# A change to a kernel

A Trainium2 kernel in raw Bass. Each change is traced through the code before it is run; then its result is given, and at the end why.

## The inputs

From the reference program:

~~~python
kernel_name = 'mk_prb_d1_jaxref_r4_e54384'
_drawn_inputs = setup_inputs
def setup_inputs(seed: int=0):
    np.random.seed(seed)
    _w = jnp.asarray
    def _L0_attn_setup():
        import jax, jax.numpy as jnp
        import numpy as np
        NUM_HEADS = 16
        ROPE_BASE = 10000.0
        def _rotate_half(x):
            xr = x.reshape(*x.shape[:-1], -1, 2)
            x1, x2 = (xr[..., 0], xr[..., 1])
            return jnp.stack((-x2, x1), axis=-1).reshape(x.shape)
        def _rope(x):
            hd = x.shape[-1]
            n = x.shape[-2]
            inv_freq = 1.0 / ROPE_BASE ** (jnp.arange(0, hd, 2, dtype=jnp.float32) / hd)
            freqs = jnp.outer(jnp.arange(n, dtype=jnp.float32), inv_freq)
            freqs = jnp.repeat(freqs, 2, axis=-1)
            return x * jnp.cos(freqs) + _rotate_half(x) * jnp.sin(freqs)
        key = jax.random.key(seed)
        k0, k1, k2 = jax.random.split(key, 3)
        B, N, D = (2, 512, 256)
        X = jax.random.normal(k0, (B, N, D), jnp.float32)
        Wqkv = jax.random.normal(k1, (D, 3 * D), jnp.float32) * D ** (-0.5)
        Wout = jax.random.normal(k2, (D, D), jnp.float32) * D ** (-0.5)
        bout = jnp.zeros((D,), jnp.float32)
        return {'X': X, 'Wqkv': Wqkv, 'Wout': Wout, 'bout': bout}
    _L0_attn_in = _L0_attn_setup()
    def _L0_ffn_setup():
        import jax, jax.numpy as jnp
        import numpy as np
        NUM_TRUE = 8
        NUM_NULL = 2
        NUM_EXPERTS = NUM_TRUE + NUM_NULL
        TOP_K = 2
        key = jax.random.key(seed)
        k0, k1, k2 = jax.random.split(key, 3)
        B, S, D = (4, 512, 256)
        inputs = jax.random.normal(k0, (B, S, D), dtype=jnp.float32)
        gate_w = jax.random.normal(k1, (NUM_EXPERTS, D), dtype=jnp.float32) * 0.02
        gate_b = jnp.zeros((NUM_EXPERTS,), dtype=jnp.float32)
        expert_w = jax.random.normal(k2, (NUM_TRUE, D, D), dtype=jnp.float32) * 0.02
        expert_b = jnp.zeros((NUM_TRUE, D), dtype=jnp.float32)
        return {'inputs': inputs, 'gate_w': gate_w, 'gate_b': gate_b, 'expert_w': expert_w, 'expert_b': expert_b}
    _L0_ffn_in = _L0_ffn_setup()
    _d = {'L0_attn_X': _L0_attn_in['X'], 'L0_attn_Wqkv': _L0_attn_in['Wqkv'], 'L0_attn_Wout': _L0_attn_in['Wout'], 'L0_attn_bout': _L0_attn_in['bout'], 'L0_ffn_gate_w': _L0_ffn_in['gate_w'], 'L0_ffn_gate_b': _L0_ffn_in['gate_b'], 'L0_ffn_expert_w': _L0_ffn_in['expert_w'], 'L0_ffn_expert_b': _L0_ffn_in['expert_b']}
    _x0 = _d['L0_attn_X']
    _d['L0_attn_X'] = jax.random.normal(jax.random.fold_in(jax.random.key(seed), 1), (2, 2048, 256), dtype=_x0.dtype)
    del _x0
    return _d
def setup_inputs(seed=0):
    import zlib
    import numpy as np
    out = dict(_drawn_inputs(seed))
    spreads = {'L0_attn_bout': (0.0, 0.1), 'L0_ffn_gate_b': (0.0, 0.1), 'L0_ffn_expert_b': (0.0, 0.1)}
    factors = {}
    for name, (base, spread) in spreads.items():
        noise = np.random.default_rng([zlib.crc32(name.encode()), seed]).standard_normal(out[name].shape)
        drawn = base * np.exp(spread * noise) if base else spread * noise
        out[name] = jnp.asarray(drawn.astype(out[name].dtype))
    for name, factor in factors.items():
        out[name] = (out[name] * factor).astype(out[name].dtype)
    return out
~~~

## The kernel

This version passes the check below. Parts that the changes do not touch are left out, as marked.

~~~python
from contextlib import ExitStack
import numpy as np
import concourse.bass as bass
from concourse import mybir
ALU = mybir.AluOpType
ACT = mybir.ActivationFunctionType
AX = mybir.AxisListType
F32 = mybir.dt.float32
# ... lines 9 to 14 stand in the diff
EXPERTS, GATES = 8, 10
EPS = 1e-5
SCALE = HD ** -0.5
# ... lines 18 to 20 left out
CH = 512
CT = CH // P
CHUNKS = N // CH
QKT = 2 * D // P
HG = 4
# ... lines 26 to 34 stand in the diff
def project(nc, x, wqk, wvg, we, be, bout, gb, cos, sin, qk_s, v_s, acc):
    with ExitStack() as ctx:
        sb = lambda n, s, d=F32: ctx.enter_context(nc.sbuf_tensor(n, s, d))
        sems = []
        def sem(n):
            sems.append(ctx.enter_context(nc.semaphore(n)))
# ... lines 41 to 84 left out
        cs = [sb(f"cs{i}", [P, CT, EXPERTS]) for i in range(2)]
        c9T = sb("c9T", [EXPERTS + 1, CH])
# ... lines 87 to 93 stand in the diff
        psB = ctx.enter_context(nc.psum_tensor("psB", [P, D], F32))
        x_in = [ctx.enter_context(nc.semaphore(f"x_in{i}")) for i in range(3)]
# ... lines 96 to 98 left out
        const = sem("const")
# ... lines 100 to 119 left out
        qk_ok = sem("qk_ok")
        each = lambda n: [sem(f"{n}{k}") for k in range(QKT)]
# ... lines 122 to 129 stand in the diff
        moe_read = [sem(f"moe_read{i}") for i in range(4)]
        cT_ps = sem("cT_ps")
# ... lines 132 to 135 left out
        carrier = sem("carrier")
        norm_step = sem("norm_step")
# ... lines 138 to 144 stand in the diff
        NB = B
        block = ctx.enter_context(nc.Block())
        @block.sync
        def _(sp):
# ... lines 149 to 152 left out
            def load_trig(j):
                sp.dma_start(trig[:, 0, :], cos[:, bass.ds(j * CH, CH)]).then_inc(trig_in, 16)
                sp.dma_start(trig[:, 1, :], sin[:, bass.ds(j * CH, CH)]).then_inc(trig_in, 16)
# ... lines 156 to 168 left out
            def stores(s, j, b, before_last):
                sp.wait_ge(vg_ok, ONE + s * CT + CT)
# ... lines 171 to 174 left out
                for k in range(QKT):
                    if k == 1 and b == 1 and before_last:
                        for q in range(QKT):
                            sp.wait_ge(rope_ok[q], ONE + s + 1)
                            sp.wait_ge(sum_ok[q], ONE + s + 1)
                        sp.sem_inc(carrier, 1)
# ... lines 181 to 190 stand in the diff
            for b in range(NB):
                stores(2 * (CHUNKS - 1) + b, CHUNKS - 1, b, False)
            for b in range(2):
                sp.wait_ge(v_stored[b], ONE + 16 * (HEADS // HG) * CHUNKS)
            for k in range(QKT):
                sp.wait_ge(part_stored[k], ONE + 16 * STORES * NB * CHUNKS)
        @block.gpsimd
        def _(pool):
# ... lines 199 to 211 left out
            for b in range(NB):
                nc.gpsimd.memset(vst[b][:, :, :, :], 1.0).then_inc(const, 1)
                nc.gpsimd.memset(c9[b][:, :, :], 1.0).then_inc(const, 1)
            def body(j):
                pool.wait_ge(trig_in, ONE + 32 * j + 32)
                for b in range(NB):
                    s = 2 * j + b
                    def rotate(k):
                        pool.wait_ge(rope_ok[k], ONE + s + 1)
                        step(nc.gpsimd.tensor_tensor(swp[k][:, :], swp[k][:, :], trig[:, 1, :], ALU.mult))
                        pool.wait_ge(pool_step, ONE + 1 + QKT * s + k + 1)
                        nc.gpsimd.tensor_tensor(rot[k][:, :], rot[k][:, :], swp[k][:, :], ALU.add
# ... lines 224 to 247 stand in the diff
        def _(act):
            def deviation(s):
                act.wait_ge(stats, ONE + s + 1)
                nc.scalar.activation(std[:, :], mv[:, :, 1], ACT.Sqrt, bias=eps[:, :]).then_inc(std_ok, 1)
            def copy_xT(s, b):
                for k in range(KC):
                    act.wait_ge(xT_ps, ONE + KC * s + k + 1)
                    nc.scalar.copy(xnT[b][:, k, :], psT[:, k, :]).then_inc(xT_ok, 1)
# ... lines 256 to 260 left out
            def copy_v(s, j, b, first=False):
                act.wait_ge(v_stored[b], ONE + 16 * (HEADS // HG) * j)
                for t in range(CT):
                    act.wait_ge(vg_ps, ONE + CT * s + t + 1)
                    unscaled(vst[b][:, t, :, 0:HD], psT[:, t % 2, 0:D].rearrange("p (h d) -> p h d", d=HD), OF_V,
                             first).then_inc(vcol, 1)
                    unscaled(lg[b][:, t, :], psT[:, t % 2, D:D + GATES], OF_G, first).then_inc(vg_ok, 1)
                act.wait_ge(gate_in, ONE + s + 1)
                nc.scalar.activation(ge[:, :, :], gl[:, :, :], ACT.Exp).then_inc(gate_e, 1)
            def copy_q(s, k, first=False):
                act.wait_ge(qk_ps, ONE + QKT * s + k + 1)
                act.wait_ge(rope_ok[(k - 2) % QKT], ONE + s + k // 2)
                unscaled(qs[k % 2][:, :], psQ[:, :], OF_QK, first).then_inc(qk_ok, 1)
            def high(s, k):
# ... lines 275 to 283 stand in the diff
            act.wait_ge(const, ONE + 1)
            deviation(0)
            copy_xT(0, 0)
            deviation(1)
            act.wait_ge(const, ONE + 7)
# ... lines 289 to 292 left out
            for e in range(EXPERTS):
                if e == EXPERTS // 2:
                    copy_q(0, 2, True)
                high_w(wp, we_sb, slice(e * D, (e + 1) * D), OF_E)
# ... lines 297 to 307 stand in the diff
                    if last and b == 1:
                        continue
# ... lines 310 to 314 left out
                    copy_q(s + 1, 1)
                    high(s + 1, 0)
# ... lines 317 to 328 stand in the diff
        @block.vector
        def _(dve):
            def tile_of(j, b, t):
                return acc[:, bass.ds(j * CT + b * TT + t, 1), :].rearrange("p o d -> p (o d)")
            def norm_a(s, j, b):
                base = (CT + 1) * s
# ... lines 335 to 407 left out
            GA, GB = 2, 21
# ... lines 409 to 651 left out
def attend(nc, qk_s, v_s, wout, identf, wo, on):
    with ExitStack() as ctx:
        sb = lambda n, s, d=F32: ctx.enter_context(nc.sbuf_tensor(n, s, d))
        sems = []
        def sem(n):
            sems.append(ctx.enter_context(nc.semaphore(n)))
# ... lines 658 to 675 stand in the diff
        psS = ctx.enter_context(nc.psum_tensor("psS", [P, SB, CH], F32))
        psP = ctx.enter_context(nc.psum_tensor("psP", [P, 2, 2 * CH], F32))
        psO = ctx.enter_context(nc.psum_tensor("psO", [P, CH], F32))
        q_in = each("q_in", 2)
        k_in = each("k_in", 2)
        v_in = pair("v_in")
        m_in = each("m_in", CHUNKS)
        const = sem("const_b")
        blank = ctx.enter_context(nc.semaphore("blank"))
        one_rows = sem("one_rows")
        s_ps = sem("s_ps")
        s_read = [sem(f"s_read{i}") for i in range(SB)]
# ... lines 688 to 691 left out
        item_ps = pair("item_ps")
        item_ok = pair("item_ok")
        m_step = sem("m_step")
        carrier = sem("carrier_b")
        pool_b = sem("pool_b")
        wo_in = sem("wo_in")
        WALK = (3, 2, 0, 1)
# ... lines 699 to 702 left out
        units = [(c, kt) for c in WALK for kt in tiles(c)]
        NU = len(units)
        diag = [kt - CT * c if kt >= CT * c else None for c, kt in units]
        q0s = [0 if d is None else d * P for d in diag]
        ends = [u for u in range(NU) if u == NU - 1 or units[u + 1][0] != units[u][0]]
# ... lines 708 to 724 stand in the diff
            seq = []
            for ahead, c in chunks:
                its = of_chunk(ahead, c)
                if carried is not None:
                    its.insert(LATER, ("m",) + carried)
                seq += its
                carried = (ahead, c)
# ... lines 732 to 737 stand in the diff
                queue.append(("m", 0, 1))
            LAT = 200
            inf = float("inf")
            order = []
            t, act, dve, pool = 0.0, 0.0, 0.0, 0.0
# ... lines 743 to 761 stand in the diff
            for it in queue:
                if it[0] == "q":
                    last_q[it[1], it[2] // CT] = it
            while ns < scores or nv < NU or queue or outs or acts:
                while acts:
                    kind, u = acts[0][:2]
                    if kind == "e":
# ... lines 769 to 775 stand in the diff
                                pool = max(pool, act + LAT) + 700
                                mask_end[u] = pool
# ... lines 778 to 787 left out
                slot = n % 2
                item, item_at = None, inf
                if outs and (copied[outs[0]] + LAT <= max(t, slot_free[slot]) or not queue):
                    item, item_at = ("o", 0, units[outs[0]][0]), max(slot_free[slot], copied[outs[0]] + LAT)
                elif queue and (len(queue) > KEPT or nv == NU):
                    item = queue[0]
                    item_at = slot_free[slot]
                    if item[0] == "m":
                        item_at = max(item_at, parts_at[item[1:]] + LAT)
                s_at = pv_at = inf
# ... lines 798 to 810 stand in the diff
                        pv_at = max(pv_at, copied.get(nv - 1, inf) + LAT)
                t = max(t, min(item_at, s_at, pv_at))
                early = item_cost > (AHEAD + unit_cost / unit_total) * item_total
# ... lines 814 to 823 stand in the diff
                    dve = max(dve, t + LAT) + work
                    slot_free[slot] = dve + LAT
# ... lines 826 to 849 stand in the diff
        lists = {more: [x for x in orders[more] if is_item(x)] for more in orders}
# ... lines 851 to 857 left out
            return NI // 2 * g + (NF + n) // 2
# ... lines 859 to 880 stand in the diff
            def load(g, r, half):
                load_q(g, r, half)
                load_k(g, r, half)
# ... lines 884 to 895 stand in the diff
            store_m(n % 2, n // 2, 0, 0, 3)
            load(1, 1, 1)
            load(1, 1, 0)
            sp.dma_start(wo[:, :, :], wout.rearrange("(k p) n -> p k n", p=P)).then_inc(wo_in, 16)
            def body(j, last):
                for r in range(2):
                    g = 2 * j + r
                    more = not (last and r == 1)
                    n = 0
                    for x in orders[more]:
                        if x[0] == "m":
                            store_m(slot_of(n), uses(g, n), M_TURN[x[1:]], r ^ x[1], x[2])
                        elif x[0] == "pv" and x[1] in ends and units[x[1]][0] in FREED and not last:
                            u = x[1]
                            sp.wait_ge(pv_ok[u % 2], ONE + PER_SLOT * g + u // 2 + 1)
                            sp.sem_inc(carrier, 1)
# ... lines 912 to 915 left out
            body(GROUPS // 2 - 1, True)
            sp.wait_ge(wo_in, ONE + 16)
        @block.gpsimd
# ... lines 919 to 933 stand in the diff
                    for u, (c, kt) in enumerate(units):
                        if diag[u] is not None:
                            for h in range(HG):
                                n = u * HG + h
                                pool.wait_ge(s_read[n % SB], ONE + PER_BANK[n % SB] * g + n // SB + 1)
                            v = probs[u % 2][:, :, q0s[u]:q0s[u] + P]
                            pool.sem_inc(carrier, 1)
                            nc.gpsimd.affine_select(out=v, in_=v, compare_op=ALU.is_ge, fill=0.0, base=0,
                                                    pattern=[[0, HG], [1, P]], channel_multiplier=-1
                                                    ).then_inc(masked, 1)
            with pool.Fori(0, GROUPS // 2) as j:
# ... lines 945 to 955 stand in the diff
                    def copy_out(n):
                        u = ends[n]
                        act.wait_ge(pv_ok[u % 2], ONE + PER_SLOT * g + u // 2 + 1)
                        act.wait_ge(r_ok, ONE + CHUNKS * g + n)
                        nc.scalar.copy(ot[:, :], psO[:, :]).then_inc(o_copied, 1)
                    for u, (c, kt) in enumerate(units):
                        q0 = q0s[u]
                        act.wait_ge(pv_ok[u % 2], ONE + PER_SLOT * g + u // 2)
# ... lines 964 to 970 stand in the diff
                    copy_out(CHUNKS - 1)
            with act.Fori(0, GROUPS // 2) as j:
# ... lines 973 to 1002 stand in the diff
                nc.vector.reciprocal(rs[:, n % 2, :, :], t[:, :, :, HD]).then_inc(r_ok, 1)
                dve.wait_ge(r_ok, ONE + at + 1)
                dst = on[:, bass.ds(j, 1), c * CT:(c + 1) * CT, r * GR:(r + 1) * GR].rearrange("p o t (h w) -> p (o t) h w", h=HG)
                nc.vector.tensor_tensor(dst, t[:, :, :, 0:HD],
                                        rs[:, n % 2, :, :].unsqueeze(3).to_broadcast([P, CT, HG, HD]), ALU.mult
# ... lines 1008 to 1014 stand in the diff
                if item[0] == "m":
                    turned(n % 2, 0)
                    continue
# ... lines 1018 to 1021 left out
            def body(j, last):
                for r in range(2):
                    g = 2 * j + r
                    more = not (last and r == 1)
                    items = lists[more]
                    for n, item in enumerate(items):
                        slot = slot_of(n)
                        dve.wait_ge(item_ps[slot], ONE + uses(g, n) + 1)
                        if item[0] == "q":
                            reduce(item, slot)
                            key = (item[1], item[2] // CT)
                            if not any(x[0] == "q" and (x[1], x[2] // CT) == key for x in items[n + 1:]):
                                parts(4 * g + M_PARTS[key], key[1], [(slot_of(k), uses(g, k)) for k in (n - 1, n)])
# ... lines 1035 to 1047 stand in the diff
            with dve.Fori(0, GROUPS // 2 - 1) as j:
                body(j, False)
# ... lines 1050 to 1105 stand in the diff
                    more = not (last and r == 1)
                    def pv(u):
                        c, kt = units[u]
                        q0, end = q0s[u], u in ends
                        if diag[u] is None:
                            for h in range(HG):
                                n = u * HG + h
                                pe.wait_ge(s_read[n % SB], ONE + PER_BANK[n % SB] * g + n // SB + 1)
                        else:
                            pe.wait_ge(masked, ONE + DG * g + sum(d is not None for d in diag[:u]) + 1)
# ... lines 1116 to 1153 left out
def output(nc, wo, ident, acc, on, out):
    with ExitStack() as ctx:
        sem = lambda n: ctx.enter_context(nc.semaphore(n))
        aT = [ctx.enter_context(nc.sbuf_tensor(f"aT{i}", [P, KC, P], F32)) for i in range(2)]
        psT = ctx.enter_context(nc.psum_tensor("psT_c", [P, 4, CH], F32))
# ... lines 1159 to 1192 left out
        def _(act):
            for t in range(TILES):
# ... lines 1195 to 1197 left out
                nc.scalar.copy(aT[t % 2][:, :, :].rearrange("p k n -> p (k n)"), psT[:, t % 4, 0:D]).then_inc(t_ok, 1)
        @block.vector
        def _(dve):
            for t in range(TILES):
# ... lines 1202 to 1208 stand in the diff
        with nc.sbuf_tensor("on", [P, B * KC, TT, P], F32) as on, nc.sbuf_tensor("wo", [P, KC, D], F32) as wo, \
                nc.sbuf_tensor("identf", [P, P], F32) as identf:
# ... lines 1211 to 1242 left out
~~~

## The check

Each version is built for the chip and then run in the instruction-level simulator with its race detector on. The run must end, and the outputs must be finite and agree with the reference within bounds. A version can fail by a data race, a semaphore race, a deadlock, NaN or inf, wrong values, a read of memory that it has not written, or a refusal by the build. The simulator fills memory that was never written with NaN and refuses most reads of bytes that still belong to an earlier tile.

## Change 1, to the kernel above

~~~diff
--- before.py
+++ after.py
@@ -9,6 +9,7 @@
 BF16 = mybir.dt.bfloat16
 U32 = mybir.dt.uint32
 F16 = mybir.dt.float16
+F32R = mybir.dt.float32r
 P = 128
 B, N, D = 2, 2048, 256
 HEADS, HD = 16, 16
@@ -26,9 +27,12 @@
 GROUPS = B * HEADS // HG
 GR = HG * HD
 VW = 32
-BLOCKS = ((3, 0), (2, 1), (1, 2))
-PR = sum(n for n, _ in BLOCKS) * HD
-MR = 3
+NP = 2
+SIDES = 2
+PAIRS = HG // SIDES
+ROW0 = P // SIDES
+PR = 3 * HD
+MR = 2
 LOW = -3.0e38
 XSCALE = 2.0 ** 11
 ONE = 1
@@ -87,7 +91,7 @@
         odd = [sb(f"odd{i}", [P, D]) for i in range(2)]
         rot = [sb(f"rot{i}", [P, CH]) for i in range(QKT)]
         swp = [sb(f"swp{i}", [P, CH]) for i in range(QKT)]
-        part = [sb(f"part{i}", [P, 3, CH], BF16) for i in range(QKT)]
+        part = [sb(f"part{i}", [P, NP, CH], F32R) for i in range(QKT)]
         psT = ctx.enter_context(nc.psum_tensor("psT", [P, 2, CH], F32))
         psQ = ctx.enter_context(nc.psum_tensor("psQ", [P, CH], F32))
         psM = ctx.enter_context(nc.psum_tensor("psM", [P, 4, CH], F32))
@@ -122,8 +126,6 @@
         rope_ok = each("rope_ok")
         sum_ok = each("sum_ok")
         high_ok = each("high_ok")
-        rest_ok = each("rest_ok")
-        mid_ok = each("mid_ok")
         split_ok = each("split_ok")
         part_stored = each("part_stored")
         moe_ps = sem("moe_ps")
@@ -138,7 +140,7 @@
         gate_step = sem("gate_step")
         sum_step = sem("sum_step")
         pool_step = sem("pool_step")
-        STORES = 3 * P // GR
+        STORES = NP * P // GR
         WS = 5
         QKV_PARTS = ((wqp, wqk_sb, slice(0, 2 * D), OF_QK), (wvp, wvg_sb, slice(0, D), OF_V),
                      (wvp, wvg_sb, slice(D, D + GATES), OF_G))
@@ -181,10 +183,10 @@
                         load_trig(j + 1)
                     sp.wait_ge(split_ok[k], ONE + s + 1)
                     for i in range(P // GR):
-                        for p in range(3):
+                        for p in range(NP):
                             dst = qk_s[k // 2, b * (HEADS // HG) + k % 2 * (P // GR) + i, p, :, bass.ds(j, 1), :, :]
                             sp.dma_start(dst.rearrange("d o h n -> h d (o n)"),
-                                         part[k][i * GR:(i + 1) * GR, p, :]).then_inc(part_stored[k], 16)
+                                         part[k][i * GR:(i + 1) * GR, p, :].bitcast(F32)).then_inc(part_stored[k], 16)
             with sp.Fori(0, CHUNKS - 1) as j:
                 for b in range(NB):
                     stores(2 * j + b, j, b, True)
@@ -224,24 +226,16 @@
                                                 ).then_inc(sum_ok[k], 1)
                     def rest(k):
                         pool.wait_ge(high_ok[k], ONE + s + 1)
-                        nc.gpsimd.tensor_tensor(rot[k][:, :], rot[k][:, :], part[k][:, 0, :], ALU.subtract
-                                                ).then_inc(rest_ok[k], 1)
-                    def third(k):
-                        pool.wait_ge(mid_ok[k], ONE + s + 1)
-                        nc.gpsimd.tensor_tensor(part[k][:, 2, :], rot[k][:, :], part[k][:, 1, :], ALU.subtract
-                                                ).then_inc(split_ok[k], 1)
+                        nc.gpsimd.tensor_tensor(part[k][:, 1, :], rot[k][:, :], part[k][:, 0, :].bitcast(F32),
+                                                ALU.subtract).then_inc(split_ok[k], 1)
                     rotate(0)
                     rotate(1)
                     rest(0)
                     rotate(2)
                     rest(1)
-                    third(0)
                     rotate(3)
                     rest(2)
-                    third(1)
                     rest(3)
-                    third(2)
-                    third(3)
             with pool.Fori(0, CHUNKS) as j:
                 body(j)
         @block.scalar
@@ -275,9 +269,6 @@
                 act.wait_ge(sum_ok[k], ONE + s + 1)
                 act.wait_ge(part_stored[k], ONE + 16 * STORES * s)
                 nc.scalar.copy(part[k][:, 0, :], rot[k][:, :]).then_inc(high_ok[k], 1)
-            def mid(s, k):
-                act.wait_ge(rest_ok[k], ONE + s + 1)
-                nc.scalar.copy(part[k][:, 1, :], rot[k][:, :]).then_inc(mid_ok[k], 1)
             def high_w(parts, whole, cols, of):
                 nc.scalar.activation(parts[:, 0, :, cols], whole[:, :, cols], ACT.Copy, scale=wscale[:, of:of + 1]
                                      ).then_inc(wh_ok, 1)
@@ -297,11 +288,8 @@
             copy_q(0, 3, True)
             for parts, whole, cols, of in QKV_PARTS:
                 high_w(parts, whole, cols, of)
-            high(0, 0)
-            for k in range(1, QKT):
+            for k in range(QKT):
                 high(0, k)
-                mid(0, k - 1)
-            mid(0, QKT - 1)
             def body(j, last):
                 for b in range(NB):
                     s = 2 * j + b
@@ -317,12 +305,8 @@
                     copy_q(s + 1, 2)
                     copy_q(s + 1, 3)
                     high(s + 1, 1)
-                    mid(s + 1, 0)
                     high(s + 1, 2)
-                    mid(s + 1, 1)
                     high(s + 1, 3)
-                    mid(s + 1, 2)
-                    mid(s + 1, 3)
             with act.Fori(0, CHUNKS - 1) as j:
                 body(j, False)
             body(CHUNKS - 1, True)
@@ -658,18 +642,20 @@
             return sems[-1]
         pair = lambda n: [sem(f"{n}{i}") for i in range(2)]
         each = lambda n, m: [[sem(f"{n}{i}{c}") for c in range(m)] for i in range(2)]
-        Qs = [sb(f"Qs{i}", [PR + MR, CHUNKS, HG, CH], BF16) for i in range(2)]
-        Ks = [sb(f"Ks{i}", [PR + MR, CHUNKS, HG, CH], BF16) for i in range(2)]
+        Qs = [sb(f"Qs{i}", [P, CHUNKS, PAIRS, CH], F32R) for i in range(2)]
+        Ks = [sb(f"Ks{i}", [P, CHUNKS, PAIRS, CH], F32R) for i in range(2)]
         Vs = [sb(f"Vs{i}", [P, TT, HG * VW]) for i in range(2)]
         probs = [sb(f"probs{i}", [P, HG, CH]) for i in range(2)]
-        causal = sb("causal", [P, P], BF16)
-        ones = sb("ones", [P, CH], BF16)
+        eye = sb("eye", [P, 2, P], BF16)
+        later = sb("later", [P, 2, P], BF16)
+        ones = sb("ones", [P, CH])
         MQ = HG * CT
-        blk = sb("blk", [P, CHUNKS * MQ, 2])
-        nm = sb("nm", [P, MQ])
-        nmp = sb("nmp", [P, P // MQ, MQ], BF16)
-        nmT = [sb(f"nmT{i}", [MR * MQ, P], BF16) for i in range(2)]
-        identb = sb("identb", [P, P], BF16)
+        KB = CHUNKS
+        blk = sb("blk", [P, CHUNKS * MQ, KB])
+        nm = sb("nm", [P, SIDES, MQ // SIDES])
+        nmp = sb("nmp", [P, P], F32R)
+        MROWS = MR * MQ
+        nmT = [sb(f"nmT{i}", [MROWS, P], F32R) for i in range(2)]
         ot = sb("ot", [P, CH])
         rs = sb("rs", [P, 2, CT, HG])
         SB = 3
@@ -708,17 +694,17 @@
         PER_BANK = [len(range(i, NU * HG, SB)) for i in range(SB)]
         PER_SLOT = NU // 2
         DG = sum(d is not None for d in diag)
-        LOADS = len(BLOCKS)
-        W = 2 * CH
+        LOADS = 2 * SIDES
+        MLOADS = 16 * SIDES
         def of_chunk(ahead, c):
             head, full = [], []
             for qt in range(c * CT, c * CT + CT):
-                k0 = W if qt * P >= W else 0
-                keys = (qt + 1) * P - k0
-                nh = 4 if keys <= W // 4 else 2 if keys <= W // 2 else 1
-                head += [("q", ahead, qt, h, nh, k0, keys, True) for h in range(0, HG, nh)]
-                if k0:
-                    full += [("q", ahead, qt, h, 1, 0, W, False) for h in range(HG)]
+                w = (qt % CT + 1) * P
+                if 2 * w <= CH:
+                    head.append(("q", ahead, qt, 0, PAIRS, c, w, True))
+                else:
+                    head += [("q", ahead, qt, p, 1, c, w, True) for p in range(PAIRS)]
+                full += [("q", ahead, qt, p, 1, kc, CH, False) for kc in range(c) for p in range(PAIRS)]
             return head + full
         LATER = 2
         def with_m(chunks, carried):
@@ -732,6 +718,8 @@
             return seq
         first_items = with_m([(1, 3), (1, 0)], None)
         NF = len(first_items)
+        def columns(item):
+            return item[4] * SIDES * item[6]
         def schedule(more):
             queue = with_m([(0, 2), (0, 1)] + ([(1, 3), (1, 0)] if more else []), (0, 0))
             if not more:
@@ -743,19 +731,19 @@
             slot_free = [300.0, 1200.0]
             parts_at = {(0, 0): 0.0}
             m_at = {3: 0.0, 0: 0.0}
-            s_end, read_end, pv_end, mask_end, copied = {(0, h): 0.0 for h in range(SB)}, {}, {}, {}, {}
+            s_end, read_end, pv_end, mask_end, copied = {(0, h): 0.0 for h in range(SIDES)}, {}, {}, {}, {}
             acts = []
             for u in range(NU):
                 acts += [("e", u, h) for h in range(HG)]
                 if u - 1 in ends:
                     acts.append(("c", u - 1))
             acts.append(("c", NU - 1))
-            ns, nv, n_item = SB, 0, 0
-            scores = NU * HG + (SB if more else 0)
+            ns, nv, n_item = SIDES, 0, 0
+            scores = NU * HG + (SIDES if more else 0)
             outs = []
             AHEAD = 0.04 if more else 0.3
             KEPT = 1 if more else 0
-            item_total = sum(x[4] * x[6] + 70 for x in queue if x[0] == "q")
+            item_total = sum(columns(x) + 70 for x in queue if x[0] == "q")
             unit_total = sum(CH - q + 60 for q in q0s)
             item_cost = unit_cost = 0
             last_q = {}
@@ -769,7 +757,7 @@
                         h = acts[0][2]
                         if (u, h) not in s_end or (u >= 2 and u - 2 not in pv_end):
                             break
-                        act = max(act, s_end[u, h] + LAT, pv_end.get(u - 2, 0.0) + LAT) + (CH - q0s[u]) * 0.833 + 60
+                        act = max(act, s_end[u, h] + LAT, pv_end.get(u - 2, 0.0) + LAT) + (CH - q0s[u]) * 0.833 + 50
                         read_end[u, h] = act
                         if h == HG - 1:
                             if diag[u] is not None:
@@ -798,13 +786,17 @@
                 if ns < scores:
                     u, h = divmod(ns, HG)
                     s_at = 0.0
+                    for k in range(SIDES):
+                        if u == NU:
+                            before = max(n for n in range(NU * HG) if n % SB == h + k)
+                        else:
+                            before = ns + k - SB
+                        if before >= 0:
+                            s_at = max(s_at, read_end.get(divmod(before, HG), inf) + LAT)
                     if u == NU:
-                        before = max(n for n in range(NU * HG) if n % SB == h)
-                        s_at = max(read_end.get(divmod(before, HG), inf) + LAT, m_at.get(-1, inf))
-                    else:
-                        s_at = read_end.get(divmod(ns - SB, HG), inf) + LAT
-                        if units[u][1] == 0:
-                            s_at = max(s_at, m_at.get(units[u][0], inf))
+                        s_at = max(s_at, m_at.get(-1, inf))
+                    elif units[u][1] == 0:
+                        s_at = max(s_at, m_at.get(units[u][0], inf))
                 if nv < NU:
                     pv_at = mask_end.get(nv, inf) + LAT
                     if units[nv][1] == 0 and nv:
@@ -814,10 +806,10 @@
                 starved = s_at <= t and act < t + 300
                 if item_at <= t and not ((early or starved) and min(s_at, pv_at) <= t):
                     if item[0] == "q":
-                        cols = item[4] * item[6]
-                        cost, work = cols * 0.417 + (60 * item[4] if item[7] else 0) + 20, cols * 1.042 + 70
+                        cols = columns(item)
+                        cost, work = item[4] * (item[6] * 0.417 + (115 if item[7] else 0)) + 60, cols * 1.042 + 70
                     elif item[0] == "m":
-                        cost, work = 60, 200
+                        cost, work = 110, 200
                     else:
                         cost, work = 480, 900
                     t += cost
@@ -826,24 +818,25 @@
                     if item[0] == "m":
                         m_at[item[2] if item[1] == 0 else -1] = dve + 2500
                     if item[0] == "q":
-                        item_cost += item[4] * item[6] + 70
+                        item_cost += columns(item) + 70
                         if last_q[item[1], item[2] // CT] is item:
-                            dve += 1000
+                            dve += 600
                             parts_at[item[1], item[2] // CT] = dve
                     outs.pop(0) if item[0] == "o" else queue.pop(0)
                     order.append(item)
                     n_item += 1
                 elif pv_at <= t and not s_at <= t:
-                    t += (CH - q0s[nv]) * 1.75 + 30
+                    t += (CH - q0s[nv]) * 1.667 + 150
                     unit_cost += CH - q0s[nv] + 60
                     pv_end[nv] = t
                     order.append(("pv", nv))
                     nv += 1
                 else:
-                    t += (CH - q0s[ns // HG % NU]) * 0.417 + 5
-                    s_end[divmod(ns, HG)] = t
+                    t += (CH - q0s[ns // HG % NU]) * 0.417 + 30
+                    for k in range(SIDES):
+                        s_end[divmod(ns + k, HG)] = t
                     order.append(("s",) + divmod(ns, HG))
-                    ns += 1
+                    ns += SIDES
             return order
         orders = {more: schedule(more) for more in (True, False)}
         is_item = lambda x: x[0] in "qmo"
@@ -859,22 +852,27 @@
         block = ctx.enter_context(nc.Block())
         @block.sync
         def _(sp):
-            def rows_of(n):
-                first = sum(m for m, _ in BLOCKS[:n]) * HD
-                return slice(first, first + BLOCKS[n][0] * HD)
             HC = CHUNKS // 2
             def load_q(g, r, half):
                 cs = slice(half * HC, (half + 1) * HC)
-                for i, (n, p) in enumerate(BLOCKS):
-                    sp.dma_start(Qs[r][rows_of(i), cs, :, :].rearrange("r c h n -> r (c h n)"),
-                                 qk_s[0, g, 0:n, :, cs, :, :].rearrange("p d c h n -> (p d) (c h n)")
+                for a in range(SIDES):
+                    at, hs = a * ROW0, slice(a * PAIRS, (a + 1) * PAIRS)
+                    sp.dma_start(Qs[r][at:at + HD, cs, :, :].bitcast(F32).rearrange("r c q n -> r c (q n)"),
+                                 qk_s[0, g, 0, :, cs, hs, :].rearrange("d c q n -> d c (q n)")
+                                 ).then_inc(q_in[r][half], 16)
+                    sp.dma_start(Qs[r][at + HD:at + PR, cs, :, :].bitcast(F32).rearrange("r c q n -> r c (q n)"),
+                                 qk_s[0, g, :, :, cs, hs, :].rearrange("p d c q n -> (p d) c (q n)")
                                  ).then_inc(q_in[r][half], 16)
             def load_k(g, r, half):
                 cs = slice(half * HC, (half + 1) * HC)
-                for i, (n, p) in enumerate(BLOCKS):
-                    src = qk_s[1, g, p, :, cs, :, :].rearrange("d c h n -> d (c h n)")
-                    sp.dma_start(Ks[r][rows_of(i), cs, :, :].rearrange("r c h n -> r (c h n)"),
-                                 src.unsqueeze(0).to_broadcast([n, HD, HC * HG * CH])).then_inc(k_in[r][half], 16)
+                for a in range(SIDES):
+                    at, hs = a * ROW0, slice(a * PAIRS, (a + 1) * PAIRS)
+                    sp.dma_start(Ks[r][at:at + 2 * HD, cs, :, :].bitcast(F32).rearrange("r c q n -> r c (q n)"),
+                                 qk_s[1, g, :, :, cs, hs, :].rearrange("p d c q n -> (p d) c (q n)")
+                                 ).then_inc(k_in[r][half], 16)
+                    sp.dma_start(Ks[r][at + 2 * HD:at + PR, cs, :, :].bitcast(F32).rearrange("r c q n -> r c (q n)"),
+                                 qk_s[1, g, 0, :, cs, hs, :].rearrange("d c q n -> d c (q n)")
+                                 ).then_inc(k_in[r][half], 16)
             def load_v(g, r, half):
                 ts = slice(half * HC * CT, (half + 1) * HC * CT)
                 sp.dma_start(Vs[r][:, ts, :], v_s[g, :, ts, :]).then_inc(v_in[r], 16)
@@ -884,12 +882,19 @@
                 load_v(g, r, half)
             def store_m(slot, count, turn, r, c):
                 sp.wait_ge(item_ok[slot], ONE + count + 1)
-                sp.dma_start(Qs[r][PR:PR + MR, c, :, :].rearrange("r h n -> r (h n)"),
-                             nmT[turn % 2][:, :]).then_inc(m_in[r][c], 16)
+                for a in range(SIDES):
+                    sp.dma_start(Qs[r][a * ROW0 + PR:a * ROW0 + PR + MR, c, :, :].bitcast(F32).rearrange("r q n -> r (q n)"),
+                                 nmT[turn % 2][a * MROWS // SIDES:(a + 1) * MROWS // SIDES, :].bitcast(F32)).then_inc(m_in[r][c], 16)
             load_k(0, 0, 1)
             load_q(0, 0, 1)
             load_k(0, 0, 0)
             load_q(0, 0, 0)
+            sp.wait_ge(blank, 3)
+            for r in range(2):
+                for a in range(SIDES):
+                    sp.dma_start(Ks[r][a * ROW0 + PR:a * ROW0 + PR + MR, :, :, :].bitcast(F32).rearrange("r c q n -> r (c q) n"),
+                                 ones[0:MR, :].unsqueeze(1).to_broadcast([MR, CHUNKS * PAIRS, CH])
+                                 ).then_inc(one_rows, 16)
             load_v(0, 0, 0)
             load_v(0, 0, 1)
             n = first_items.index(("m", 1, 3))
@@ -919,15 +924,22 @@
         def _(pool):
             for every in sems:
                 pool.sem_inc(every, ONE)
-            nc.gpsimd.memset(causal[:, :], 0.0).then_inc(pool_b, 1)
-            nc.gpsimd.memset(identb[:, :], 0.0).then_inc(pool_b, 1)
+            nc.gpsimd.memset(eye[:, :, :], 0.0).then_inc(pool_b, 1)
+            nc.gpsimd.memset(later[:, :, :], 0.0).then_inc(pool_b, 1)
             nc.gpsimd.memset(identf[:, :], 0.0).then_inc(pool_b, 1)
             pool.wait_ge(pool_b, ONE + 3)
-            nc.gpsimd.affine_select(out=causal[:, :], in_=causal[:, :], compare_op=ALU.is_ge, fill=LOW, base=0,
+            for a in range(SIDES):
+                rows = slice(a * ROW0, (a + 1) * ROW0)
+                for i in range(2):
+                    pool.wait_ge(const, ONE + 2 * (2 * a + i))
+                    nc.gpsimd.affine_select(out=later[rows, i, :], in_=later[rows, i, :], compare_op=ALU.is_ge, fill=LOW,
+                                            base=i * ROW0, pattern=[[-1, P]], channel_multiplier=1).then_inc(const, 1)
+                    pool.wait_ge(const, ONE + 2 * (2 * a + i) + 1)
+                    nc.gpsimd.affine_select(out=eye[rows, i, :], in_=eye[rows, i, :], compare_op=ALU.not_equal, fill=1.0,
+                                            base=i * ROW0, pattern=[[-1, P]], channel_multiplier=1).then_inc(const, 1)
+            pool.wait_ge(const, ONE + 4 * SIDES)
+            nc.gpsimd.affine_select(out=identf[:, :], in_=identf[:, :], compare_op=ALU.not_equal, fill=1.0, base=0,
                                     pattern=[[-1, P]], channel_multiplier=1).then_inc(const, 1)
-            for eye in (identb, identf):
-                nc.gpsimd.affine_select(out=eye[:, :], in_=eye[:, :], compare_op=ALU.not_equal, fill=1.0, base=0,
-                                        pattern=[[-1, P]], channel_multiplier=1).then_inc(const, 1)
             def body(j):
                 for r in range(2):
                     g = 2 * j + r
@@ -945,11 +957,6 @@
                 body(j)
         @block.scalar
         def _(act):
-            act.wait_ge(blank, 1)
-            for r in range(2):
-                nc.scalar.copy(Ks[r][PR:PR + MR, :, :, :].rearrange("r c h n -> r (c h) n"),
-                               ones[PR:PR + MR, :].unsqueeze(1).to_broadcast([MR, CHUNKS * HG, CH])
-                               ).then_inc(one_rows, 1)
             def body(j):
                 for r in range(2):
                     g = 2 * j + r
@@ -964,7 +971,7 @@
                         for h in range(HG):
                             n = u * HG + h
                             act.wait_ge(s_ps, ONE + NU * HG * g + n + 1)
-                            nc.scalar.activation(probs[u % 2][:, h, q0:CH], psS[:, n % SB, q0:CH], ACT.Exp,
+                            nc.scalar.activation(probs[u % 2][:, h % SIDES * PAIRS + h // SIDES, q0:CH], psS[:, n % SB, q0:CH], ACT.Exp,
                                                  scale=SCALE).then_inc(s_read[n % SB], 1)
                         if u - 1 in ends:
                             copy_out(ends.index(u - 1))
@@ -973,30 +980,31 @@
                 body(j)
         @block.vector
         def _(dve):
-            MS = 5
+            MS = 3
             def parts(turn, c, waits):
                 at = MS * turn
                 for slot, count in waits:
                     dve.wait_ge(item_ok[slot], ONE + count + 1)
-                nc.vector.tensor_reduce(nm[:, :], blk[:, c * MQ:(c + 1) * MQ, :], AX.X, ALU.max, negate=True
+                halves = nmp[:, 0:MROWS].rearrange("p (a i m) -> p a i m", a=SIDES, i=MR)
+                nc.vector.tensor_reduce(nm[:, :, :].rearrange("p a m -> p (a m)"), blk[:, c * MQ:(c + 1) * MQ, :], AX.X,
+                                        ALU.max, negate=True).then_inc(m_step, 1)
+                dve.wait_ge(m_step, ONE + at + 1)
+                nc.vector.tensor_copy(halves[:, :, 0, :], nm[:, :, :]).then_inc(m_step, 1)
+                dve.wait_ge(m_step, ONE + at + 2)
+                nc.vector.tensor_tensor(halves[:, :, 1, :], nm[:, :, :], halves[:, :, 0, :].bitcast(F32), ALU.subtract
                                         ).then_inc(m_step, 1)
-                dve.wait_ge(m_step, ONE + at + 1)
-                nc.vector.tensor_copy(nmp[:, 0, :], nm[:, :]).then_inc(m_step, 1)
-                dve.wait_ge(m_step, ONE + at + 2)
-                nc.vector.tensor_tensor(nm[:, :], nm[:, :], nmp[:, 0, :], ALU.subtract).then_inc(m_step, 1)
-                dve.wait_ge(m_step, ONE + at + 3)
-                nc.vector.tensor_copy(nmp[:, 1, :], nm[:, :]).then_inc(m_step, 1)
-                dve.wait_ge(m_step, ONE + at + 4)
-                nc.vector.tensor_tensor(nmp[:, 2, :], nm[:, :], nmp[:, 1, :], ALU.subtract).then_inc(m_step, 1)
             def reduce(item, slot):
-                _, _, qt, h, nh, k0, keys, last = item
-                row = qt // CT * MQ + h * CT + qt % CT
-                nc.vector.tensor_reduce(blk[:, row:row + (nh - 1) * CT + 1:CT, int(last)],
-                                        psP[:, slot, :].rearrange("p (h n) -> p h n", h=nh)[:, :, 0:keys],
-                                        AX.X, ALU.max).then_inc(item_ok[slot], 1)
+                _, _, qt, p, np_, kc, w, last = item
+                row = qt // CT * MQ + p * CT + qt % CT
+                if np_ == 1:
+                    out = blk[:, row:row + MQ // SIDES + 1:MQ // SIDES, kc]
+                    src = psP[:, slot, :].rearrange("p (a n) -> p a n", a=SIDES)[:, :, 0:w]
+                else:
+                    out = blk[:, row:row + (HG - 1) * CT + 1:CT, kc]
+                    src = psP[:, slot, :].rearrange("p (a q n) -> p (a q) n", a=SIDES, q=PAIRS)[:, :, 0:w]
+                nc.vector.tensor_reduce(out, src, AX.X, ALU.max).then_inc(item_ok[slot], 1)
             def turned(slot, turn):
-                nc.vector.tensor_copy(nmT[turn % 2][:, :], psP[0:MR * MQ, slot, :].bitcast(BF16)[:, 0:P]
-                                      ).then_inc(item_ok[slot], 1)
+                nc.vector.tensor_copy(nmT[turn % 2][:, :], psP[0:MROWS, slot, 0:P]).then_inc(item_ok[slot], 1)
             def normalise(j, r, n, c, slot):
                 at = CHUNKS * (2 * j + r) + n
                 t = psP[:, slot, 0:CH].rearrange("p (t h w) -> p t h w", t=CT, h=HG)
@@ -1008,7 +1016,7 @@
                                         ).then_inc(item_ok[slot], 1)
             nc.vector.memset(ones[:, :], 1.0).then_inc(blank, 1)
             nc.vector.memset(blk[:, :, :], LOW).then_inc(blank, 1)
-            nc.vector.memset(nmp[:, :, :], 0.0).then_inc(blank, 1)
+            nc.vector.memset(nmp[:, :].bitcast(F32), 0.0).then_inc(blank, 1)
             dve.wait_ge(blank, 3)
             for n, item in enumerate(first_items):
                 dve.wait_ge(item_ps[n % 2], ONE + n // 2 + 1)
@@ -1035,13 +1043,13 @@
                         elif item[0] == "m":
                             ahead, c = item[1:]
                             if c == 0:
-                                dve.wait_ge(m_in[1 - r][1], ONE + 16 * (j + r))
+                                dve.wait_ge(m_in[1 - r][1], ONE + MLOADS * (j + r))
                             elif c == 2:
-                                dve.wait_ge(m_in[r][3], ONE + 16 * (j + 1))
+                                dve.wait_ge(m_in[r][3], ONE + MLOADS * (j + 1))
                             elif c == 1:
-                                dve.wait_ge(m_in[r][0], ONE + 16 * (j + 1))
+                                dve.wait_ge(m_in[r][0], ONE + MLOADS * (j + 1))
                             else:
-                                dve.wait_ge(m_in[r][2], ONE + 16 * (j + 1))
+                                dve.wait_ge(m_in[r][2], ONE + MLOADS * (j + 1))
                             turned(slot, M_TURN[item[1:]])
                         else:
                             normalise(j, r, WALK.index(item[2]), item[2], slot)
@@ -1050,56 +1058,55 @@
             body(GROUPS // 2 - 1, True)
         @block.tensor
         def _(pe):
+            def sides(rows):
+                return [slice(a * ROW0, a * ROW0 + rows) for a in range(SIDES)]
             def scores_q(item, slot, r):
-                _, _, qt, h0, nh, k0, keys, last = item
-                for i in range(nh):
-                    h, at = h0 + i, i * (W // nh)
-                    q = Qs[r][0:PR, qt // CT, h, qt % CT * P:(qt % CT + 1) * P]
-                    cuts = [k for k in (0, CH) if k < keys - (P if last else 0)]
-                    for k in cuts:
-                        w = min(CH, keys - (P if last else 0) - k)
-                        c, off = divmod(k0 + k, CH)
-                        ins = pe.matmul(psP[:, slot, at + k:at + k + w], q, Ks[r][0:PR, c, h, off:off + w],
-                                        start=True, stop=True)
-                    if last:
-                        k = keys - P
-                        c, off = divmod(k0 + k, CH)
-                        pe.matmul(psP[:, slot, at + k:at + k + P], q, Ks[r][0:PR, c, h, off:off + P],
-                                  start=True, stop=False)
-                        ins = pe.matmul(psP[:, slot, at + k:at + k + P], identb[:, :], causal[:, :],
-                                        start=False, stop=True)
+                _, _, qt, p0, np_, kc, w, last = item
+                t = qt % CT
+                for p in range(p0, p0 + np_):
+                    for a, rows in enumerate(sides(PR)):
+                        at = a * CH + (p - p0) * (CH // np_)
+                        ins = pe.matmul(psP[:, slot, at:at + w], Qs[r][rows, qt // CT, p, t * P:(t + 1) * P],
+                                        Ks[r][rows, kc, p, 0:w], start=True, stop=True)
+                    if not last:
+                        continue
+                    for i in range(2):
+                        for a, rows in enumerate(sides(ROW0)):
+                            at = a * CH + (p - p0) * (CH // np_) + w - P
+                            ins = pe.matmul(psP[:, slot, at:at + P], eye[rows, i, :], later[rows, i, :],
+                                            start=False, stop=True, skip_group_check=True)
                 ins.then_inc(item_ps[slot], 1)
             def turn_m(slot, turn):
-                pe.wait_ge(m_step, ONE + 5 * (turn + 1))
+                pe.wait_ge(m_step, ONE + 3 * (turn + 1))
                 pe.sem_inc(carrier, 1)
-                pe.transpose(psP[:, slot, :].bitcast(BF16)[:, 0:P], nmp[:, :, :].rearrange("p m n -> p (m n)"),
-                             identb[:, :]).then_inc(item_ps[slot], 1)
+                pe.transpose(psP[:, slot, 0:P], nmp[:, :].bitcast(F32), identf[:, :]).then_inc(item_ps[slot], 1)
             def arrived(count, r, of_q, of_k):
                 for half in of_q:
                     pe.wait_ge(q_in[r][half], ONE + 16 * LOADS * count)
                 for half in of_k:
                     pe.wait_ge(k_in[r][half], ONE + 16 * LOADS * count)
-            pe.wait_ge(const, ONE + 3)
+            pe.wait_ge(const, ONE + 4 * SIDES + 1)
             arrived(1, 0, (1,), (1,))
             for n, item in enumerate(first_items):
                 pe.wait_ge(item_ok[n % 2], ONE + n // 2)
                 if item[0] == "m":
                     turn_m(n % 2, 0)
                     continue
-                if n == [x[0] == "q" and x[5] == 0 for x in first_items].index(True):
+                if n == [x[0] == "q" and x[5] < 2 for x in first_items].index(True):
                     arrived(1, 0, (0,), (0,))
                 scores_q(item, n % 2, 0)
             def scores(g, j, r, u, h):
                 n, q0 = u * HG + h, q0s[u]
                 c, kt = units[u]
                 if h == 0 and kt == 0:
-                    pe.wait_ge(m_in[r][c], ONE + 16 * (j + 1))
-                pe.wait_ge(s_read[n % SB], ONE + PER_BANK[n % SB] * g + n // SB)
-                pe.matmul(psS[:, n % SB, q0:CH], Ks[r][:, kt // CT, h, kt % CT * P:(kt % CT + 1) * P],
-                          Qs[r][:, c, h, q0:CH], start=True, stop=True).then_inc(s_ps, 1)
-            pe.wait_ge(one_rows, ONE + 2)
-            for h in range(SB):
-                scores(0, 0, 0, 0, h)
+                    pe.wait_ge(m_in[r][c], ONE + MLOADS * (j + 1))
+                for a in range(SIDES):
+                    pe.wait_ge(s_read[(n + a) % SB], ONE + PER_BANK[(n + a) % SB] * g + (n + a) // SB)
+                for a, rows in enumerate(sides(PR + MR)):
+                    pe.matmul(psS[:, (n + a) % SB, q0:CH], Ks[r][rows, kt // CT, h // SIDES, kt % CT * P:(kt % CT + 1) * P],
+                              Qs[r][rows, c, h // SIDES, q0:CH], start=True, stop=True).then_inc(s_ps, 1)
+            pe.wait_ge(one_rows, ONE + 16 * 2 * SIDES)
+            scores(0, 0, 0, 0, 0)
             def body(j, last):
                 for r in range(2):
                     g = 2 * j + r
@@ -1202,7 +1209,7 @@
                 dve.wait_ge(o_ps, t + 1)
                 nc.vector.tensor_tensor(acc[:, t, :], ps[:, t % 4, 0:D], acc[:, t, :], ALU.add).then_inc(o_add, 1)
 def build(nc, x, wqk, wvg, wout, bout, gb, we, be, cos, sin, out):
-    qk_s = nc.dram_tensor("qk_scratch", [2, GROUPS, 3, HD, CHUNKS, HG, CH], BF16, kind="Internal").ap()
+    qk_s = nc.dram_tensor("qk_scratch", [2, GROUPS, NP, HD, CHUNKS, HG, CH], F32, kind="Internal").ap()
     v_s = nc.dram_tensor("v_scratch", [GROUPS, P, TT, HG * VW], F32, kind="Internal").ap()
     with nc.sbuf_tensor("acc", [P, TILES, D], F32) as acc:
         project(nc, x, wqk, wvg, we, be, bout, gb, cos, sin, qk_s, v_s, acc)
~~~

### Trace

1. The hunks, in order.
- Constants: `F32R`; `NP = 2`, `SIDES = 2`, `PAIRS = 2`, `ROW0 = 64`, `PR = 48`, `MR = 2`.
- project: `part` becomes [P,2,512] F32R; `rest_ok` and `mid_ok` go; `STORES = 2*128//64 = 4`; the store loop runs over two parts with a bitcast; Pool `rest` writes part 1; Act `mid` goes.
- attend buffers: `Qs`/`Ks` [128,4,2,512] F32R, `eye`, `later`, `ones`, `blk`, `nm`, `nmp`, `nmT`.
- `of_chunk` and `schedule`: items carry pairs and key chunks; scores advance in twos.
- SP: `load_q`, `load_k`, `store_m`, ones rows by DMA on `one_rows`.
- Pool constants on `const`; Act loses its ones copy and permutes `probs`.
- DVE `parts`, `reduce`, `turned`, `MLOADS`; PE `scores_q`, `turn_m`, `scores`.
- `qk_s` becomes F32 with NP parts.

2. project, part buffers. Act `high` waits `part_stored[k]` at ONE + 64*s. SP issues 2 row halves × 2 parts = 4 DMAs of 16 per (s,k), which is 64. Pool `rest` waits `high_ok[k]`, so its write of part 1 follows the old store through Act. SP reads after `split_ok[k]`, now raised by `rest`. Part 0 is complete by then because `rest` waited on it. The final wait, 16*4*2*4 = 512, matches eight steps of 64.

3. Is `rot` overwritten too early? The last reader used to be `third`, which raised `split_ok`; now it is `rest`, which raises the same semaphore. `high` reads earlier and is ordered by `high_ok`. The next writer of `rot` is in left-out lines; whichever edge it used, `split_ok` still means that both readers have finished.

4. Does dropping the mid/third exchange leave a cycle? Pool order is rotate 0, rotate 1, rest 0, rotate 2, rest 1, rotate 3, rest 2, rest 3. Act does high 0 before copy_q 2 and copy_q 3, then high 1, 2, 3. `rest(0)` needs high 0, which needs sum 0 from rotate 0. `rotate(2)` needs rope 2, fed by copy_q 2, which follows high 0. `rest(1)` needs high 1, after copy_q 3, which needs only rope 1 and the projection. Waits were removed and none added, so no cycle.

5. Loads. `load_q` issues 2 per side, 4 in all, and `load_k` 4; `LOADS = 4`, waits 64*count. Q rows 0..15 are part 0, rows 16..47 parts 0 and 1. K rows 0..31 are parts 0 and 1, rows 32..47 part 0. Products: q0k0, q0k1, q1k0, the right three. Side a takes heads 2a and 2a+1. The F32 bitcasts keep these HWDGE copies from casting; the Trainium skill's DMA page says that a float32r destination always casts and that a cast is SWDGE only.

6. Ones rows. SP waits `blank` at 3; `blank` has no ONE added (created outside `sem`) and DVE raises it three times. Rows 48..49 and 112..113 of both `Ks` are written, 4 DMAs, 64 in all; PE waits ONE + 16*2*2 = ONE + 64 before the first `scores`. `load_k` never touches those rows. DVE memsets wait on nothing, so SP cannot stick there.

7. Causal constants. `const` waits run ONE+0, +1, ... +7 and each select adds one; identf raises it to ONE+9, the PE's `4 * SIDES + 1`. With the channel index counted from the slice, eye[q,i,m] is 1 at m = 64i+q and later[q,i,n] is LOW where n > 64i+q. Summing the two i products gives the full causal tile. Each side carries its own copy. If the channel index were the absolute partition, side 1 would be wrong; the Trainium skill does not say, and the repeated bases fit the relative reading.

8. `scores_q` and banks. Could two row tiles meet in one bank? psP has two banks per slot; `at = a * CH + ...` puts side 0 in the first and side 1 in the second, masks included. With np_=2, p=0 finishes its matmul and both masks before p=1 starts. The PSUM page of the Trainium skill says a start clears the bits of the whole bank but not data, so the finished p=0 columns stay. Widths: w=128 or 256 at offsets 0 and 256; w=384 or 512 alone. Each output lies inside one bank. The final `ins` is the last matmul, and the TensorE page states that matmuls complete in program order, so one increment covers both sides.

9. `reduce`. np_=1 writes `row` and `row+8`, sides 0 and 1. np_=2 writes row, +4, +8, +12 from the (a q) order. Index is a*8 + p*4 + t. Slot kc of `blk` is written for kc ≤ c, and the rest stay LOW from the memset.

10. `parts` and transpose. Three increments per turn, `MS = 3`, PE waits ONE + 3*(turn+1). nmp column is a*16 + i*8 + p*4 + t, 32 columns, the rest zero. The F32 transpose uses identf, ready under `const`. `turned` copies 32 rows; `store_m` moves 16 rows of 128 = 2048 elements into [2,1024], row i, pair p, query t*128+n. Is nmp rewritten while PE reads? The m item sits at position 2 of the following chunk, whose shortest list has 6 items; `turned` waits PE before that chunk's `parts`. Closed.

11. `m_in`: 2 DMAs of 16 = MLOADS 32, and every printed wait is rescaled.

12. `scores`. For h=0, banks 0 and 1; h=2, banks 2 and 0; unit 1 h=0, n=4,5, banks 1 and 2. Two `s_read` waits use (n+a)%3 with count (n+a)//3. For n=3 that is ONE + 54g + 1, the read of n=0. Next group: n=0 waits 54 reads, which includes n=159. The two sides always differ in bank, and a bank changes row tile only after its read. Act stores head h%2*2 + h//2: 0, 2, 1, 3, matching side and pair. PV waits all four reads, so the permutation cannot expose an unwritten head.

13. Schedule and parity. Items per chunk: 6, 14, 22, 30 = 72, plus 4 m and 4 o = 80, even, so `NI // 2` holds if NI is that length. First items: 30 + 6 + 1 = 37. In chunk 3 the heads use kc=3 and the first full item is kc=0, caught by `x[5] < 2`. Score pairs start at 2; n=2,3 need only read 0, and Act has 0 and 1 available. Act's reads and PV follow from scheduled work, so the order is realisable. 160 is even, so non-more ends exactly.

14. Space. Attend: acc 32, on 32, Qs and Ks 64, Vs 16, probs 16 and small tensors near 10 KiB, about 170, under 208. project grows by 4 KiB; its total is in left-out lines. PSUM is unchanged at 3+4+1 banks.

15. Legality of F32R. Rows 0..49 and 64..113 start at legal tile positions and outputs have all 128 partitions, so the forced column group the skill mentions does no harm. Transpose dtypes agree. Values are rounded by Act, Pool or DVE before the bitcast copies; ones and zeros are exact. Whether the builder accepts a DMA as the producer of a float32r operand is not stated by the Trainium skill.

16. Weighing. No fault was found. The riskiest new access is the pair of row-tiled score matmuls on three rotating banks, closed by `pe.wait_ge(s_read[(n + a) % SB], ...)` and the distinct banks n and n+1. What remains is a build refusal over float32r or hidden space in project. The forecast is a pass.

Verdict before the run: it passes the check (chance of passing: 72 in 100).

### Result

The version passed the check. It also gave the right result on a Trainium2 chip.

## Why change 1 passed

A near version failed with a data race:

~~~text
RaceCondition: Serialization hazard (Pool instruction with Q7 core 0 reading SBUF partitions 64-79 then Pool instruction with Q7 core 4 reading SBUF partitions 64-79): the earlier instruction is Pool instruction #120 and engine Pool is only synchronized with Pool instructions through #112 when the current instruction issues; two Q7 cores both reading, or both writing, the same 16 SBUF partitions at the same time can corrupt data and hang the Pool engine (seen on trn2 hardware). Make the Pool engine wait for the earlier instruction's completion before it issues the current one.
Earlier instruction:
[cut]
~~~

From that version to this one:

~~~diff
--- before.py
+++ after.py
@@ -932,8 +932,11 @@
                 rows = slice(a * ROW0, (a + 1) * ROW0)
                 for i in range(2):
+                    pool.wait_ge(const, ONE + 2 * (2 * a + i))
                     nc.gpsimd.affine_select(out=later[rows, i, :], in_=later[rows, i, :], compare_op=ALU.is_ge, fill=LOW,
                                             base=i * ROW0, pattern=[[-1, P]], channel_multiplier=1).then_inc(const, 1)
+                    pool.wait_ge(const, ONE + 2 * (2 * a + i) + 1)
                     nc.gpsimd.affine_select(out=eye[rows, i, :], in_=eye[rows, i, :], compare_op=ALU.not_equal, fill=1.0,
                                             base=i * ROW0, pattern=[[-1, P]], channel_multiplier=1).then_inc(const, 1)
+            pool.wait_ge(const, ONE + 4 * SIDES)
             nc.gpsimd.affine_select(out=identf[:, :], in_=identf[:, :], compare_op=ALU.not_equal, fill=1.0, base=0,
                                     pattern=[[-1, P]], channel_multiplier=1).then_inc(const, 1)
@@ -1065,5 +1068,5 @@
                         at = a * CH + (p - p0) * (CH // np_)
                         ins = pe.matmul(psP[:, slot, at:at + w], Qs[r][rows, qt // CT, p, t * P:(t + 1) * P],
-                                        Ks[r][rows, kc, p, 0:w], start=True, stop=not last)
+                                        Ks[r][rows, kc, p, 0:w], start=True, stop=True)
                     if not last:
                         continue
@@ -1072,5 +1075,5 @@
                             at = a * CH + (p - p0) * (CH // np_) + w - P
                             ins = pe.matmul(psP[:, slot, at:at + P], eye[rows, i, :], later[rows, i, :],
-                                            start=False, stop=(i == 1), skip_group_check=True)
+                                            start=False, stop=True, skip_group_check=True)
                 ins.then_inc(item_ps[slot], 1)
             def turn_m(slot, turn):
~~~

The place most easily broken is the run of Pool constant builds. The side loop writes `later[rows, i, :]` and `eye[rows, i, :]` first on partitions 0 to 63, then on 64 to 127, and the `identf` select covers all 128. The Q7 cores are counted from the operand's start partition, so in a select that starts at 64, core 0 serves 64-79; in one that starts at 0, core 4 serves them. The GPSIMD page of the Trainium skill says that consecutive Pool instructions are no barrier between the cores.

The near version lacks the three `pool.wait_ge(const, ...)` lines. Its message reports core 0 reading 64-79 in an earlier Pool instruction, then core 4 reading the same partitions, with Pool synchronised only through #112. The pair is a side-1 select and the `identf` select: after the wait on `pool_b`, only the side-1 selects start at 64, and `identf` is the next instruction that starts at 0 and reaches 64-79. The buffers differ; the rule, stated by the message, is about partitions.

Here each select waits for all earlier ones: ONE+0 to ONE+7 inside the loop, and `pool.wait_ge(const, ONE + 4 * SIDES)` asks for eight increments before `identf`. The first select follows `pool.wait_ge(pool_b, ONE + 3)`, after the memsets.

The `stop=` edits also differ, but the message does not concern them.

The trace in hindsight. The forecast was right, but the line that decides against the near version was passed over. Step 7 recites the loop's `const` waits, 0 to 7, and the final value 9 correctly, as arithmetic and as the PE's threshold; it leaves out the wait at ONE+8 before `identf` and never says that this wait keeps Q7 cores apart. Step 16 names the score matmuls' banks as the riskiest access instead. Step 1's "scores advance in twos" and the bank and count recounts in steps 8 and 12 hold.

Step 4's "Act does high 0 before copy_q 2 and copy_q 3" is true of the loop body only: before the loop, `copy_q(0, 2, True)` and `copy_q(0, 3, True)` come ahead of `high(0, k)`. Those copies wait only for the projection and for rope 0 and rope 1, so no cycle arises there either. Step 13's "n=2,3 need only read 0" is right: n=2 uses bank 2 with count 0, n=3 bank 0 with count 1.

The result settles step 15's doubt about float32r and step 14's unseen space in project. Steps 3 and 13 leaned on left-out lines.

To carry over. When Pool instructions with different start partitions follow one another, check that a completion wait stands between any two whose partitions overlap, even if they touch different buffers.
